# A change to a kernel

A Trainium2 kernel in raw Bass. Each change is traced through the code before it is run; then its result is given, and at the end why.

## The inputs

The reference program's inputs, by name, type and shape:

~~~text
x: float32 [8, 256, 512]
ctx_2048: float32 [8, 256, 512]
L0_xattn_time_decay: float32 [512]
L0_xattn_time_first: float32 [512]
L0_ffn_gate_w: float32 [8, 512]
L0_ffn_w1: float32 [8, 512, 2048]
L0_ffn_b1: float32 [8, 2048]
L0_ffn_w2: float32 [8, 2048, 512]
L0_ffn_b2: float32 [8, 512]
~~~

## The kernel

This version passes the check below. Parts that the changes do not touch are left out, as marked.

~~~python
from contextlib import ExitStack
import concourse.bass as bass
from concourse import mybir
P = 128
F32 = mybir.dt.float32
F16 = mybir.dt.float16
BF16 = mybir.dt.bfloat16
I32 = mybir.dt.int32
U32 = mybir.dt.uint32
ALU = mybir.AluOpType
ACT = mybir.ActivationFunctionType
AX_X = mybir.AxisListType.X
AX_XY = mybir.AxisListType.XY
LN_EPS = 1e-5
LAG_STATES = 1
LAG_INVERSE = 2
LAG_RATIO = 3
LAG_TURN_Y = 6
LAG_RESIDUAL = 7
# ... lines 20 to 25 stand in the diff
        eng.wait_ge(sem, value)
def wkv_moe_kernel(nc, x, ctx_in, time_decay, time_first, gate_w, w1, b1, w2, b2, out):
    B, T, C = x.shape
    E, _, DFF = w1.shape
    TOPK = 2
    N = B * T
    TILES = N // P
    CT = C // P
    GB = 4
    GT = GB * P
    NG = TILES // GB
    RB = GT // T
    SEG = T + 1
    FC = 512
    FT = FC // P
# ... lines 41 to 46 stand in the diff
    out_v = out.rearrange("b t c -> (b t) c").rearrange("(n p) c -> p n c", p=P)
    with ExitStack() as ctx:
        def sb(name, shape, dt):
            return ctx.enter_context(nc.sbuf_tensor(name, shape, dt))
        def sem(name):
            return ctx.enter_context(nc.semaphore(name))
        xa = sb("xa", [P, TILES, C], F32)
        xh = sb("xh", [P, CT, N], F16)
        xl = sb("xl", [P, CT, N], F16)
        stage1 = sb("stage1", [P, CT, FC], F32)
        stage2 = sb("stage2", [P, FT, C], F32)
        ident = sb("ident", [P, P], F32)
        ones = sb("ones", [P, P], F32)
        rows = sb("rows", [P, P], F32)
        b1rows = sb("b1rows", [P, P], F32)
        gate_rows = sb("gate_rows", [E, C], F32)
# ... lines 63 to 70 stand in the diff
        b1T = sb("b1T", [P, E, DFF // P], F32)
        gT = sb("gT", [P, CT, E], F32)
        gres = sb("gres", [P, 2, CT, E], F32)
# ... lines 74 to 84 left out
        logits = sb("logits", [P, TILES, E], F32)
        tot = sb("tot", [P, E], F32)
        top = sb("top", [P, 8], F32)
        topi = sb("topi", [P, 8], U32)
        topf = sb("topf", [P, 8], F32)
        iota = sb("iota", [P, E], F32)
        pick = sb("pick", [P, TOPK, E], F32)
        lsel = sb("lsel", [P, TOPK, TILES], F32)
        lmax = sb("lmax", [P, TILES], F32)
        lexp = sb("lexp", [P, TOPK, TILES], F32)
# ... lines 95 to 113 stand in the diff
        TP = CT * RB * SEG
# ... lines 115 to 129 stand in the diff
        WS = CT * FC
        w1h = yb[:, 0:2 * WS].rearrange("p (a k f) -> p a k f", a=2, k=CT)
        w1l = yb[:, 2 * WS:4 * WS].rearrange("p (a k f) -> p a k f", a=2, k=CT)
        w2h = yb[:, 4 * WS:6 * WS].rearrange("p (a k f) -> p a k f", a=2, k=FT)
        w2l = yb[:, 6 * WS:8 * WS].rearrange("p (a k f) -> p a k f", a=2, k=FT)
        vb = arena_v[:, :].bitcast(F16)
        HS = NB * FT * GT
        hh = vb[:, 0:HS].rearrange("p (n k t) -> p n k t", n=NB, k=FT)
        hl = vb[:, HS:2 * HS].rearrange("p (n k t) -> p n k t", n=NB, k=FT)
        g32 = arena_t[:, 0:FT * GT].rearrange("p (k t) -> p k t", k=FT)
        b2b = arena_t[:, TU:TU + TOPK * C].rearrange("p (k c) -> p k c", k=TOPK)
        bt = arena_t[:, TU + TOPK * C:TU + 2 * TOPK * C].rearrange("p (k c) -> p k c", k=TOPK)
        ps = ctx.enter_context(nc.psum_tensor("ps", [P, 8, 512], F32))
        psK = [ps[:, 0, :], ps[:, 1, :]]
        psV = [ps[:, 2, :], ps[:, 3, :]]
        psY = ps[:, 4, :]
        psX = [ps[:, 5, :], ps[:, 6, :]]
# ... lines 147 to 158 stand in the diff
        d_out = sem("d_out")
        c_pool = sem("c_pool")
        c_id = sem("c_id")
        c_cols = sem("c_cols")
        c_rowsT = sem("c_rowsT")
# ... lines 164 to 169 stand in the diff
        bn_done = sem("bn_done")
        mv_ready = sem("mv_ready")
        lnv_done = sem("lnv_done")
        rstd_ready = sem("rstd_ready")
        nmr_ready = sem("nmr_ready")
# ... lines 175 to 181 stand in the diff
        sv_ready = sem("sv_ready")
        s1_ready = sem("s1_ready")
        num_done = sem("num_done")
        den_done = sem("den_done")
        lnd_done = sem("lnd_done")
        r_ready = sem("r_ready")
        y_done = sem("y_done")
# ... lines 189 to 201 left out
        rt = sem("rt")
        top_ready = sem("top_ready")
        l_ready = sem("l_ready")
        lexp_ready = sem("lexp_ready")
        rw_ready = sem("rw_ready")
        rwd_ready = sem("rwd_ready")
# ... lines 208 to 214 stand in the diff
        w2h_ready = sem("w2h_ready")
        w2l_ready = sem("w2l_ready")
        up_mm = sem("up_mm")
        g_ready = sem("g_ready")
        hh_ready = sem("hh_ready")
        hl_ready = sem("hl_ready")
        down_mm = sem("down_mm")
# ... lines 222 to 225 left out
        STEPS = TILES + LAG_LOGIT
# ... lines 227 to 233 stand in the diff
                    if more:
                        early(c + par + 1, 1 - par)
                    up(c + par, par, 1)
                    down(c + par, par, 0)
                    if more:
                        prepare(c + par + 1, 1 - par)
                    if eng is pe_engine:
                        with eng.Fori(1, NB - 1) as n:
                            up(c + par, par, n + 1)
                            down(c + par, par, n)
                    else:
                        for n in range(1, NB - 1):
                            up(c + par, par, n + 1)
                            down(c + par, par, n)
# ... lines 248 to 256 stand in the diff
        @block.sync
        def _(sp):
            for t in range(GB):
                sp.dma_start(xa[:, t, :], x_v[:, t, :]).then_inc(d_x0[t], 16)
            for g in range(NG):
                if g >= 1:
# ... lines 263 to 281 stand in the diff
                load_chunk(0, j, j)
            with sp.Fori(0, CPE) as j:
                load_chunk(1, j, j + CPE)
            with sp.Fori(0, TILES) as t:
                sp.wait_ge(acc_done, t + NCH * TILES + 1)
# ... lines 287 to 289 left out
        def _(pool):
# ... lines 291 to 294 left out
            nc.gpsimd.memset(ones[:, :], 1.0).then_inc(c_pool, 1)
# ... lines 296 to 298 left out
            nc.gpsimd.memset(mask[:, :].rearrange("p (b n) -> p b n", n=SEG)[:, :, 0:2], 0.0).then_inc(c_pool, 1)
# ... lines 300 to 322 stand in the diff
                nc.gpsimd.tensor_scalar(x2n[:, t % 2, :], xa[:, t, :], nm[:, t:t + 1], rs2[:, t:t + 1],
                                        ALU.add, ALU.mult).then_inc(x2n_ready, 1)
            for s in range(STEPS):
                if at(s, LAG_RATIO) is not None:
                    ratio(at(s, LAG_RATIO))
# ... lines 328 to 334 stand in the diff
                for k in range(TOPK):
                    nc.gpsimd.tensor_tensor(bt[:, k, :], b2b[:, k, :], rw[:, k, bass.ds(t, 1)].broadcast_to([P, C]),
                                            ALU.mult).then_inc(b2_step, 1)
                pool.wait_ge(b2_step, t * 3 + 2)
                nc.gpsimd.tensor_tensor(bt[:, 0, :], bt[:, 0, :], bt[:, 1, :], ALU.add).then_inc(b2_step, 1)
# ... lines 340 to 344 left out
        def _(act):
# ... lines 346 to 358 left out
            def first_norm(t):
                g, j = divmod(t, GB)
                act.wait_ge(nmr_ready, g + 1)
                nc.scalar.activation(kn[:, g, j, :], xa[:, t, :], ACT.Identity,
                                     scale=rstd[:, t:t + 1], bias=nmr[:, t:t + 1]).then_inc(kn_ready, 1)
            def keys(u):
# ... lines 365 to 374 stand in the diff
                    wait(act, sq_done, t)
                    nc.scalar.activation(junk, xa[:, t, :], ACT.Square,
                                         bias=nm[:, t:t + 1], accum_out=ssq[:, t:t + 1]).then_inc(sq_done, 1)
# ... lines 378 to 399 left out
            act.wait_ge(c_cols, 1)
# ... lines 401 to 407 stand in the diff
                if at(s, LAG_SPLIT) is not None:
                    high(at(s, LAG_SPLIT))
                variance_and_inverse(at(s, LAG_RESIDUAL), at(s, LAG_INVERSE))
                g, j = s // GB + 1, s % GB
                if g < NG:
                    if j == 0:
                        first_rstd(g)
                    if j == 1 or j == 2:
                        first_norm(g * GB + 2 * (j - 1))
                        first_norm(g * GB + 2 * (j - 1) + 1)
            act.wait_ge(l_ready, 1)
            nc.scalar.activation(lexp[:, :, :], lsel[:, :, :], ACT.Exp, scale=1.0 / X_SCALE).then_inc(lexp_ready, 1)
            nc.scalar.preload_act_table(ACT.Gelu_apprx_tanh)
# ... lines 421 to 446 stand in the diff
                j = t % GB
                wait(dve, mv_ready, t - GB + 1)
# ... lines 449 to 452 left out
            def minus_mean(g):
                dve.wait_ge(rstd_ready, g + 1)
                nc.vector.scalar_tensor_tensor(nmr[:, g * GB:(g + 1) * GB], mv[:, g * GB:(g + 1) * GB, 0], -1.0,
# ... lines 456 to 474 stand in the diff
                                               accum_out=sm[:, t:t + 1]).then_inc(x1_ready, 1)
                dve.wait_ge(x1_ready, t + 1)
                nc.vector.tensor_scalar(nm[:, t:t + 1], sm[:, t:t + 1], -1.0 / C, None, ALU.mult).then_inc(nm_ready, 1)
# ... lines 478 to 491 left out
            dve.wait_ge(c_rowsT, 1)
# ... lines 493 to 505 stand in the diff
                nc.vector.tensor_copy(b1T[:, :, :].rearrange("p e f -> p (e f)"), psM[:, 128:256]).then_inc(c_ready, 1)
# ... lines 507 to 540 left out
            def link(ins):
                step[0] += 1
                ins.then_inc(rt, 1)
                dve.wait_ge(rt, step[0])
# ... lines 545 to 547 left out
            link(nc.vector.max(top[:, :], tot[:, :]))
            nc.vector.max_index(topi[:, :], top[:, :], tot[:, :]).then_inc(top_ready, 1)
# ... lines 550 to 635 stand in the diff
                    dve.wait_ge(down_mm, (c + 1) * TILES + tile + 1)
                    dve.wait_ge(b2_done, tile + 1)
                    dve.wait_ge(acc_done, c * TILES + tile + 1)
                    xt = xa[:, bass.ds(tile, 1), :].rearrange("p a c -> p (a c)")
# ... lines 640 to 648 stand in the diff
            pe.wait_ge(d_rows, 32)
# ... lines 650 to 657 left out
            def turn_k(u):
# ... lines 659 to 662 left out
                for t in range(GB):
                    last = nc.tensor.transpose(psK[j % 2][:, t * P:(t + 1) * P], kn[:, g, t, j * P:(j + 1) * P],
                                               ident[:, :])
                last.then_inc(kT_ready, 1)
            def turn_v(u):
                g, j = divmod(u, CT)
                if j == 0:
                    pe.wait_ge(d_v[g], 16)
                wait(pe, v_used, u - 1)
                for t in range(GB):
                    last = nc.tensor.transpose(psV[j % 2][:, t * P:(t + 1) * P], vn[:, g * GB + t, j * P:(j + 1) * P],
                                               ident[:, :])
                last.then_inc(vT_ready, 1)
# ... lines 676 to 715 left out
            pe.wait_ge(lg_done, TILES)
            nc.tensor.matmul(psM[:, 128:128 + TILES * E], ones[:, :], logits[:, :, :].rearrange("p t e -> p (t e)"),
                             start=True, stop=True).then_inc(tot_mm, 1)
# ... lines 719 to 741 stand in the diff
                pe.wait_ge(hl_ready, c * (NB * FT) + n * FT + FT)
                for t in range(GB):
                    pe.wait_ge(acc_done, (c + 1) * TILES + n * GB + t - 1)
                    for f in range(FT):
                        hid_h = hh[:, bass.ds(n, 1), f, t * P:(t + 1) * P].rearrange("p a t -> p (a t)")
                        hid_l = hl[:, bass.ds(n, 1), f, t * P:(t + 1) * P].rearrange("p a t -> p (a t)")
                        nc.tensor.matmul(psB[t % 2], hid_h, w2h[:, par, f, :], start=(f == 0), stop=False)
                        nc.tensor.matmul(psB[t % 2], hid_h, w2l[:, par, f, :], start=False, stop=False)
# ... lines 750 to 756 stand in the diff
def kernel(**inputs):
# ... lines 758 to 763 left out
    for name in _INS:
        a = _np.ascontiguousarray(inputs[name])
        arrays[f"in_{name}_dram"] = a
        args.append(nc.dram_tensor(f"in_{name}_dram", a.shape, _mybir.dt.from_np(a.dtype), kind="ExternalInput").ap())
    for i, (shape, dtype) in enumerate(_OUTS):
        dt = _mybir.dt.from_np(_np.dtype(dtype))
        args.append(nc.dram_tensor(f"out_{i}_dram", shape, dt, kind="ExternalOutput").ap())
# ... lines 771 to 773 left out
~~~

## The check

Each version is built for the chip and then run in the instruction-level simulator with its race detector on. The run must end, and the outputs must be finite and agree with the reference within bounds. A version can fail by a data race, a semaphore race, a deadlock, NaN or inf, wrong values, a read of memory that it has not written, or a refusal by the build. The simulator fills memory that was never written with NaN and refuses most reads of bytes that still belong to an earlier tile.

## Change 1, to the kernel above

~~~diff
--- before.py
+++ after.py
@@ -20,6 +20,7 @@
 LAG_NORM = 8
 LAG_SPLIT = 9
 LAG_LOGIT = 10
+U_MAX = 80.0
 X_SCALE = 1024.0
 def wait(eng, sem, value):
     if not (isinstance(value, int) and value <= 0):
@@ -41,6 +42,7 @@
     CPE = DFF // FC
     NCH = TOPK * CPE
     NB = N // GT
+    HID, W2, NS = FT, FT + 1, FT + 2
     assert NB == 4 and FT == 4 and CT == 4 and GB == 4 and C == 512 and NCH % 2 == 0
     x_v = x.rearrange("b t c -> (b t) c").rearrange("(n p) c -> p n c", p=P)
     v_v = ctx_in.rearrange("b t c -> (b t) c").rearrange("(n p) c -> p n c", p=P)
@@ -63,8 +65,10 @@
         cols = sb("cols", [P, 2 * CT], F32)
         edec = sb("edec", [P, CT], F32)
         dcol = sb("dcol", [P, CT], F32)
-        um = sb("um", [P, CT], F32)
-        nup = sb("nup", [P, CT], F32)
+        bonus = sb("bonus", [P, CT], F32)
+        half = sb("half", [P, CT], F32)
+        minus_half = sb("minus_half", [P, CT], F32)
+        ebonus = sb("ebonus", [P, CT], F32)
         mask = sb("mask", [P, RB * SEG], F32)
         decay = sb("decay", [P, CT, RB * SEG], F32)
         eps = sb("eps", [P, 1], F32)
@@ -95,19 +99,18 @@
         lsum = sb("lsum", [P, TILES], F32)
         linv = sb("linv", [P, TILES], F32)
         rw = sb("rw", [P, TOPK, TILES], F32)
-        ptmp = sb("ptmp", [P, TILES, E], F32)
-        b1tmp = sb("b1tmp", [P, DFF // P, E], F32)
+        ptmp = sb("ptmp", [P, TOPK, TILES, E], F32)
+        b1tmp = sb("b1tmp", [P, TOPK, DFF // P, E], F32)
         b1c = sb("b1c", [P, TOPK, DFF // P], F32)
         mb = sb("mb", [P, TOPK], F32)
         mb2 = sb("mb2", [P, NCH], F32)
-        mx = sb("mx", [P, NCH, 2], F32)
-        q = sb("q", [P, NCH, 3], F32)
-        eb = sb("eb", [P, 2, 3], I32)
-        eh = sb("eh", [P, 2, 3], I32)
-        ei = sb("ei", [P, 2, 3], I32)
-        scale = sb("scale", [P, 2, 3], F32)
-        descale = sb("descale", [P, 2, 3], F32)
-        gsc = sb("gsc", [P, 2], F32)
+        mx = sb("mx", [P, NCH, NS], F32)
+        q = sb("q", [P, NCH, NS], F32)
+        mq = sb("mq", [P, NCH], F32)
+        eb = sb("eb", [P, 2, NS], I32)
+        scale = sb("scale", [P, 2, NS], F32)
+        descale = sb("descale", [P, 2, NS], F32)
+        gsc = sb("gsc", [P, 2, FT], F32)
         bias = sb("bias", [P, 2, FT], F32)
         rwc = sb("rwc", [P, NCH, TILES], F32)
         rwd = sb("rwd", [P, 2, TILES], F32)
@@ -115,15 +118,13 @@
         TU = CT * GT
         arena_y = sb("arena_y", [P, NG * TU], F32)
         arena_v = sb("arena_v", [P, NG * TU], F32)
-        arena_t = sb("arena_t", [P, 2 * TU + 2 * TP], F32)
+        arena_t = sb("arena_t", [P, TU + 3 * TP], F32)
         arena_s = sb("arena_s", [P, 3 * C], F32)
         kn = arena_y[:, :].rearrange("p (g t c) -> p g t c", g=NG, t=GB)
         yT = arena_y[:, :].rearrange("p (g k n) -> p g k n", g=NG, k=CT)
         vn = arena_v[:, :].rearrange("p (n c) -> p n c", c=C)
         ek = arena_t[:, 0:TU].rearrange("p (k n) -> p k n", k=CT)
-        ekv = arena_t[:, TU:2 * TU].rearrange("p (k n) -> p k n", k=CT)
-        s1 = arena_t[:, 2 * TU:2 * TU + TP].rearrange("p (k n) -> p k n", k=CT)
-        sv = arena_t[:, 2 * TU + TP:2 * TU + 2 * TP].rearrange("p (k n) -> p k n", k=CT)
+        s1, eav, sv = [arena_t[:, TU + i * TP:TU + (i + 1) * TP].rearrange("p (k n) -> p k n", k=CT) for i in range(3)]
         x2n = arena_s[:, 0:2 * C].rearrange("p (a c) -> p a c", a=2)
         junk = arena_s[:, 2 * C:3 * C]
         yb = arena_y[:, :].bitcast(F16)
@@ -147,12 +148,13 @@
         psM = ps[:, 7, :]
         psA = [ps[:, n, :] for n in range(FT)]
         psB = [ps[:, 4, :], ps[:, 5, :]]
-        psS = ps[:, 6, 0:3]
+        psS = ps[:, 6, 0:NS]
         d_x0 = [sem(f"d_x0_{t}") for t in range(GB)]
         d_x = [sem(f"d_x{g}") for g in range(1, NG)]
         d_v = [sem(f"d_v{g}") for g in range(NG)]
         d_rows = sem("d_rows")
         d_gate = sem("d_gate")
+        d_w1f = [sem(f"d_w1f{f}") for f in range(FT)]
         d_w1 = sem("d_w1")
         d_w2 = sem("d_w2")
         d_b2 = sem("d_b2")
@@ -164,6 +166,7 @@
         c_edec = sem("c_edec")
         c_dcol = sem("c_dcol")
         c_dve = sem("c_dve")
+        c_bonus = sem("c_bonus")
         c_gateT = sem("c_gateT")
         c_g3 = sem("c_g3")
         c_ready = sem("c_ready")
@@ -175,7 +178,7 @@
         kn_ready = sem("kn_ready")
         kT_ready = sem("kT_ready")
         vT_ready = sem("vT_ready")
-        ek_ready = sem("ek_ready")
+        k1_ready = sem("k1_ready")
         keys_ready = sem("keys_ready")
         sv_in = sem("sv_in")
         v_used = sem("v_used")
@@ -208,7 +211,10 @@
         mx_done = sem("mx_done")
         q_ready = sem("q_ready")
         sum_ready = sem("sum_ready")
-        sc_step = sem("sc_step")
+        eb_ready = sem("eb_ready")
+        de_ready = sem("de_ready")
+        gsc_ready = sem("gsc_ready")
+        bias_ready = sem("bias_ready")
         sc_ready = sem("sc_ready")
         w1h_ready = sem("w1h_ready")
         w1l_ready = sem("w1l_ready")
@@ -227,7 +233,7 @@
         def at(s, lag):
             return s - lag if 0 <= s - lag < TILES else None
         pe_engine = nc.tensor
-        def walk_chunks(eng, up, down, early, prepare):
+        def walk_chunks(eng, up, down, early, prepare, start):
             def pair(c, last):
                 for par in range(2):
                     more = not (last and par == 1)
@@ -248,9 +254,7 @@
                     if more:
                         up(c + par + 1, 1 - par, 0)
                     down(c + par, par, NB - 1)
-            early(0, 0)
-            prepare(0, 0)
-            up(0, 0, 0)
+            start()
             with eng.Fori(0, NCH // 2 - 1) as i:
                 pair(2 * i, False)
             pair(NCH - 2, True)
@@ -263,19 +267,24 @@
                     sp.dma_start(xa[:, g * GB:(g + 1) * GB, :], x_v[:, g * GB:(g + 1) * GB, :]).then_inc(d_x[g - 1], 16)
                 sp.dma_start(vn[:, g * GB:(g + 1) * GB, :], v_v[:, g * GB:(g + 1) * GB, :]).then_inc(d_v[g], 16)
             sp.wait_ge(top_ready, 1)
-            picked = [sp.value_load(topi[0:1, k:k + 1], min_val=0, max_val=E - 1) for k in range(TOPK)]
+            picked = [sp.value_load(topi[0:1, 0:1], min_val=0, max_val=E - 1)]
+            def w1_part(k, j):
+                return w1[bass.ds(picked[k], 1), :, bass.ds(j * FC, FC)].rearrange("e (k p) f -> p (e k) f", p=P)
+            def w2_part(k, j):
+                return w2[bass.ds(picked[k], 1), bass.ds(j * FC, FC), :].rearrange("e (k p) d -> p (e k) d", p=P)
             def load_chunk(k, j, c):
-                wait(sp, w1h_ready, c)
-                wait(sp, w1l_ready, c)
-                sp.dma_start(stage1[:, :, :],
-                             w1[bass.ds(picked[k], 1), :, bass.ds(j * FC, FC)]
-                             .rearrange("e (k p) f -> p (e k) f", p=P)).then_inc(d_w1, 16)
-                wait(sp, w2h_ready, c)
-                wait(sp, w2l_ready, c)
-                sp.dma_start(stage2[:, :, :],
-                             w2[bass.ds(picked[k], 1), bass.ds(j * FC, FC), :]
-                             .rearrange("e (k p) d -> p (e k) d", p=P)).then_inc(d_w2, 16)
-            load_chunk(0, 0, 0)
+                sp.wait_ge(w1h_ready, c * FT)
+                sp.wait_ge(w1l_ready, c * FT)
+                sp.dma_start(stage1[:, :, :], w1_part(k, j)).then_inc(d_w1, 16)
+                sp.wait_ge(w2h_ready, c)
+                sp.wait_ge(w2l_ready, c)
+                sp.dma_start(stage2[:, :, :], w2_part(k, j)).then_inc(d_w2, 16)
+            for f in range(FT):
+                sp.dma_start(stage1[:, :, f * P:(f + 1) * P],
+                             w1[bass.ds(picked[0], 1), :, f * P:(f + 1) * P]
+                             .rearrange("e (k p) f -> p (e k) f", p=P)).then_inc(d_w1f[f], 16)
+            sp.dma_start(stage2[:, :, :], w2_part(0, 0)).then_inc(d_w2, 16)
+            picked.append(sp.value_load(topi[0:1, 1:2], min_val=0, max_val=E - 1))
             for k in range(TOPK):
                 sp.dma_start(b2b[:, k, :], b2[bass.ds(picked[k], 1), :].broadcast_to([P, C])).then_inc(d_b2, 16)
             with sp.Fori(1, CPE) as j:
@@ -300,23 +309,22 @@
             nc.gpsimd.memset(s1.rearrange("p k (b n) -> p (k b) n", n=SEG)[:, :, 0:1], 1.0).then_inc(c_pool, 1)
             for e in range(E):
                 nc.gpsimd.memset(iota[:, e:e + 1], float(e)).then_inc(c_pool, 1)
-            def shifted(buf, j):
-                return buf[:, j, :].rearrange("p (b n) -> p b n", n=SEG)[:, :, 0:T]
-            def sums(u):
+            def rows_of(buf, j):
+                return buf[:, j, :].rearrange("p (b n) -> p b n", n=T)
+            def padded(buf, j):
+                return buf[:, j, :].rearrange("p (b n) -> p b n", n=SEG)
+            def denominator(u):
                 j = u % CT
-                pool.wait_ge(sv_ready, u + 1)
-                num = ekv[:, j, :].rearrange("p (b n) -> p b n", n=T)
-                nc.gpsimd.tensor_tensor(num, num, shifted(sv, j), ALU.add).then_inc(num_done, 1)
                 pool.wait_ge(s1_ready, u + 1)
-                den = ek[:, j, :].rearrange("p (b n) -> p b n", n=T)
-                nc.gpsimd.tensor_tensor(den, den, shifted(s1, j), ALU.add).then_inc(den_done, 1)
+                nc.gpsimd.tensor_tensor(rows_of(ek, j), rows_of(ek, j), padded(s1, j)[:, :, 0:T],
+                                        ALU.add).then_inc(den_done, 1)
             def ratio(u):
                 g, j = divmod(u, CT)
                 pool.wait_ge(r_ready, u + 1)
                 pool.wait_ge(num_done, u + 1)
                 if j == 0:
                     pool.wait_ge(kT_ready, g * CT + CT)
-                nc.gpsimd.tensor_tensor(yT[:, g, j, :], ekv[:, j, :], ek[:, j, :], ALU.mult).then_inc(y_done, 1)
+                nc.gpsimd.tensor_tensor(rows_of(yT[:, g], j), padded(eav, j)[:, :, 1:SEG], rows_of(ek, j), ALU.mult).then_inc(y_done, 1)
             def second_norm(t):
                 pool.wait_ge(rs2_ready, t + 1)
                 wait(pool, x2T_ready, t - 1)
@@ -328,7 +336,7 @@
                 if at(s, LAG_NORM) is not None:
                     second_norm(at(s, LAG_NORM))
                 if at(s, LAG_STATES) is not None:
-                    sums(at(s, LAG_STATES))
+                    denominator(at(s, LAG_STATES))
             pool.wait_ge(rw_ready, 1)
             pool.wait_ge(d_b2, 16 * TOPK)
             with pool.Fori(0, TILES) as t:
@@ -365,10 +373,10 @@
                 j = u % CT
                 act.wait_ge(kT_ready, u + 1)
                 wait(act, y_done, u - CT + 1)
-                nc.scalar.activation(ek[:, j, :], psK[j % 2], ACT.Exp, bias=um[:, j:j + 1]).then_inc(ek_ready, 1)
                 nc.scalar.activation(s1[:, j, :].rearrange("p (b n) -> p b n", n=SEG)[:, :, 1:SEG],
                                      psK[j % 2].rearrange("p (b n) -> p b n", n=T), ACT.Exp,
-                                     bias=nup[:, j:j + 1]).then_inc(keys_ready, 1)
+                                     bias=minus_half[:, j:j + 1]).then_inc(k1_ready, 1)
+                nc.scalar.activation(ek[:, j, :], psK[j % 2], ACT.Exp, bias=half[:, j:j + 1]).then_inc(keys_ready, 1)
             def variance_and_inverse(t, u):
                 if t is not None:
                     act.wait_ge(nm_ready, t + 1)
@@ -401,7 +409,8 @@
             nc.scalar.activation(edec[:, :], cols[:, 0:CT], ACT.Exp).then_inc(c_edec, 1)
             act.wait_ge(c_edec, 1)
             nc.scalar.activation(dcol[:, :], edec[:, :], ACT.Exp, scale=-1.0).then_inc(c_dcol, 1)
-            act.wait_ge(c_dve, 2)
+            act.wait_ge(c_bonus, 3)
+            nc.scalar.activation(ebonus[:, :], bonus[:, :], ACT.Exp).then_inc(c_bonus, 1)
             for s in range(STEPS):
                 if at(s, 0) is not None:
                     keys(at(s, 0))
@@ -421,26 +430,51 @@
             def early(c, par):
                 pass
             def prepare(c, par):
-                act.wait_ge(sc_ready, c + 1)
-                wait(act, up_mm, (c - 1) * NB * FT)
-                nc.scalar.activation(w1h[:, par, :, :], stage1[:, :, :], ACT.Identity,
-                                     scale=scale[:, par, 0:1]).then_inc(w1h_ready, 1)
-                wait(act, down_mm, c * TILES)
+                act.wait_ge(up_mm, (c - 1) * (NB * FT) + 1)
+                act.wait_ge(sc_ready, c + NS)
+                for f in range(FT):
+                    high_w1(par, f)
+                act.wait_ge(down_mm, c * TILES)
+                high_w2(par)
+            def high_w1(par, f):
+                nc.scalar.activation(w1h[:, par, :, f * P:(f + 1) * P], stage1[:, :, f * P:(f + 1) * P],
+                                     ACT.Identity, scale=scale[:, par, f:f + 1]).then_inc(w1h_ready, 1)
+            def high_w2(par):
                 nc.scalar.activation(w2h[:, par, :, :], stage2[:, :, :], ACT.Identity,
-                                     scale=scale[:, par, 1:2]).then_inc(w2h_ready, 1)
+                                     scale=scale[:, par, W2:W2 + 1]).then_inc(w2h_ready, 1)
             def up(c, par, n):
+                if isinstance(n, int) and n == 0:
+                    act.wait_ge(gsc_ready, c + FT)
+                    act.wait_ge(bias_ready, c + 1)
                 for f in range(FT):
                     u = c * (NB * FT) + n * FT + f
                     act.wait_ge(up_mm, u + 1)
                     wait(act, hl_ready, u - FT + 1)
-                    nc.scalar.activation(g32[:, f, :], psA[f], ACT.Gelu_apprx_tanh,
-                                         scale=gsc[:, par:par + 1],
-                                         bias=bias[:, par, f:f + 1]).then_inc(g_ready, 1)
+                    gelu(par, f)
                     act.wait_ge(g_ready, u + 1)
                     act.wait_ge(down_mm, c * TILES + n * GB + GB)
-                    nc.scalar.activation(hh[:, bass.ds(n, 1), f, :].rearrange("p a t -> p (a t)"), g32[:, f, :],
-                                         ACT.Identity, scale=scale[:, par, 2:3]).then_inc(hh_ready, 1)
-            walk_chunks(act, up, lambda c, par, n: None, early, prepare)
+                    high_hidden(par, n, f)
+            def gelu(par, f):
+                nc.scalar.activation(g32[:, f, :], psA[f], ACT.Gelu_apprx_tanh, scale=gsc[:, par, f:f + 1],
+                                     bias=bias[:, par, f:f + 1]).then_inc(g_ready, 1)
+            def high_hidden(par, n, f):
+                nc.scalar.activation(hh[:, n, f, :], g32[:, f, :], ACT.Identity,
+                                     scale=scale[:, par, HID:HID + 1]).then_inc(hh_ready, 1)
+            def start():
+                for f in range(FT):
+                    act.wait_ge(sc_ready, f + 1)
+                    high_w1(0, f)
+                act.wait_ge(bias_ready, 1)
+                for f in range(FT):
+                    act.wait_ge(gsc_ready, f + 1)
+                    act.wait_ge(up_mm, f + 1)
+                    gelu(0, f)
+                    act.wait_ge(sc_ready, HID + 1)
+                    act.wait_ge(g_ready, f + 1)
+                    high_hidden(0, 0, f)
+                act.wait_ge(sc_ready, W2 + 1)
+                high_w2(0)
+            walk_chunks(act, up, lambda c, par, n: None, early, prepare, start)
         @block.vector
         def _(dve):
             def statistics(t):
@@ -456,19 +490,25 @@
                                                rstd[:, g * GB:(g + 1) * GB], ALU.mult, ALU.mult).then_inc(nmr_ready, 1)
             def states(u):
                 j = u % CT
-                dve.wait_ge(keys_ready, u + 1)
+                dve.wait_ge(k1_ready, u + 1)
                 dve.wait_ge(vT_ready, u + 1)
                 vt = psV[j % 2].rearrange("p (b n) -> p b n", n=T)
+                s13 = s1[:, j, :].rearrange("p (b n) -> p b n", n=SEG)
+                eav3 = eav[:, j, :].rearrange("p (b n) -> p b n", n=SEG)
                 sv3 = sv[:, j, :].rearrange("p (b n) -> p b n", n=SEG)
-                s13 = s1[:, j, :].rearrange("p (b n) -> p b n", n=SEG)
-                nc.vector.tensor_copy(sv3[:, :, 0], vt[:, :, 0]).then_inc(sv_in, 1)
-                nc.vector.tensor_tensor(sv3[:, :, 1:SEG], s13[:, :, 1:SEG], vt, ALU.mult).then_inc(sv_in, 1)
-                nc.vector.tensor_tensor(ekv[:, j, :], ek[:, j, :], psV[j % 2], ALU.mult).then_inc(v_used, 1)
-                dve.wait_ge(sv_in, 2 * u + 2)
-                nc.vector.tensor_tensor_scan(sv[:, j, :], decay[:, j, :], sv[:, j, :], 0.0,
-                                             ALU.mult, ALU.add).then_inc(sv_ready, 1)
+                nc.vector.tensor_copy(eav3[:, :, 0], vt[:, :, 0]).then_inc(sv_in, 1)
+                nc.vector.tensor_tensor(eav3[:, :, 1:SEG], s13[:, :, 1:SEG], vt, ALU.mult).then_inc(v_used, 1)
+                dve.wait_ge(v_used, u + 1)
                 nc.vector.tensor_tensor_scan(s1[:, j, :], decay[:, j, :], s1[:, j, :], 0.0,
                                              ALU.mult, ALU.add).then_inc(s1_ready, 1)
+                dve.wait_ge(sv_in, u + 1)
+                nc.vector.tensor_tensor_scan(sv[:, j, :], decay[:, j, :], eav[:, j, :], 0.0,
+                                             ALU.mult, ALU.add).then_inc(sv_ready, 1)
+                dve.wait_ge(sv_ready, u + 1)
+                if u == 0:
+                    dve.wait_ge(c_bonus, 4)
+                nc.vector.scalar_tensor_tensor(eav3[:, :, 1:SEG], eav3[:, :, 1:SEG], ebonus[:, j:j + 1],
+                                               sv3[:, :, 0:T], ALU.mult, ALU.add).then_inc(num_done, 1)
             def residual(t):
                 dve.wait_ge(yT_ready, t + 1)
                 nc.vector.scalar_tensor_tensor(xa[:, t, :], psY, 1.0, xa[:, t, :], ALU.mult, ALU.add,
@@ -493,13 +533,15 @@
             nc.vector.tensor_copy(cols[:, :], psM[:, 0:2 * CT]).then_inc(c_cols, 1)
             minus_mean(0)
             dve.wait_ge(c_cols, 1)
-            nc.vector.tensor_scalar(um[:, :], cols[:, CT:2 * CT], 0.0, None, ALU.min).then_inc(c_dve, 1)
-            nc.vector.tensor_scalar(nup[:, :], cols[:, CT:2 * CT], 0.0, -1.0, ALU.max, ALU.mult).then_inc(c_dve, 1)
+            nc.vector.tensor_scalar(bonus[:, :], cols[:, CT:2 * CT], U_MAX, -U_MAX, ALU.min, ALU.max).then_inc(c_bonus, 1)
+            dve.wait_ge(c_bonus, 1)
+            nc.vector.tensor_scalar(half[:, :], bonus[:, :], 0.5, None, ALU.mult).then_inc(c_bonus, 1)
+            nc.vector.tensor_scalar(minus_half[:, :], bonus[:, :], -0.5, None, ALU.mult).then_inc(c_bonus, 1)
             dve.wait_ge(c_pool, 6 + E)
             dve.wait_ge(c_dcol, 1)
             for j in range(CT):
                 nc.vector.tensor_scalar(decay[:, j, :], mask[:, :], dcol[:, j:j + 1], None, ALU.mult).then_inc(c_dve, 1)
-            dve.wait_ge(c_dve, 2 + CT)
+            dve.wait_ge(c_dve, CT)
             def gate_parts():
                 dve.wait_ge(c_gateT, 1)
                 nc.vector.tensor_copy(gT[:, :, :], psM[:, 64:64 + CT * E].rearrange("p (k e) -> p k e", k=CT)).then_inc(c_g3, 1)
@@ -550,86 +592,145 @@
             dve.wait_ge(top_ready, 1)
             link(nc.vector.tensor_copy(topf[:, :], topi[:, :]))
             for k in range(TOPK):
-                link(nc.vector.tensor_scalar(pick[:, k, :], iota[:, :], topf[:, k:k + 1], None, ALU.is_equal))
+                nc.vector.tensor_scalar(pick[:, k, :], iota[:, :], topf[:, k:k + 1], None, ALU.is_equal).then_inc(rt, 1)
+            step[0] += TOPK
+            dve.wait_ge(rt, step[0])
             for k in range(TOPK):
-                link(nc.vector.tensor_tensor(b1tmp[:, :, :], b1T[:, :, :].rearrange("p e f -> p f e"),
-                                             pick[:, k:k + 1, :].broadcast_to([P, DFF // P, E]), ALU.mult))
-                link(nc.vector.tensor_reduce(b1c[:, k, :], b1tmp[:, :, :], AX_X, ALU.add))
-                link(nc.vector.tensor_reduce(mb[:, k:k + 1], b1c[:, k, :], AX_X, ALU.max, apply_absolute_value=True))
-                link(nc.vector.tensor_tensor(mb[:, k:k + 1], mb[:, k:k + 1], mb[:, k:k + 1], ALU.mult))
-                link(nc.vector.tensor_scalar(mb2[:, k * CPE:(k + 1) * CPE], mb[:, k:k + 1].broadcast_to([P, CPE]),
-                                             2.0, None, ALU.mult))
+                nc.vector.tensor_tensor(ptmp[:, k, :, :], logits[:, :, :],
+                                        pick[:, k:k + 1, :].broadcast_to([P, TILES, E]), ALU.mult).then_inc(rt, 1)
+            step[0] += TOPK
+            dve.wait_ge(rt, step[0])
+            link(nc.vector.tensor_reduce(lsel[:, :, :], ptmp[:, :, :, :], AX_X, ALU.add))
+            link(nc.vector.tensor_tensor(lmax[:, :], lsel[:, 0, :], lsel[:, 1, :], ALU.max))
+            for k in range(TOPK):
+                nc.vector.tensor_tensor(lsel[:, k, :], lsel[:, k, :], lmax[:, :], ALU.subtract).then_inc(l_ready, 1)
+            for k in range(TOPK):
+                nc.vector.tensor_tensor(b1tmp[:, k, :, :], b1T[:, :, :].rearrange("p e f -> p f e"),
+                                        pick[:, k:k + 1, :].broadcast_to([P, DFF // P, E]), ALU.mult).then_inc(rt, 1)
+            step[0] += TOPK
+            dve.wait_ge(rt, step[0])
+            link(nc.vector.tensor_reduce(b1c[:, :, :], b1tmp[:, :, :, :], AX_X, ALU.add))
+            def bound_b1():
+                link(nc.vector.tensor_reduce(mb[:, :], b1c[:, :, :], AX_X, ALU.max, apply_absolute_value=True))
+                link(nc.vector.scalar_tensor_tensor(mb[:, :], mb[:, :], 4.0, mb[:, :], ALU.mult, ALU.mult))
+                link(nc.vector.tensor_copy(mb2[:, :].rearrange("p (k c) -> p k c", k=TOPK),
+                                           mb[:, :].rearrange("p (k c) -> p k c", c=1).broadcast_to([P, TOPK, CPE])))
             def router_weights():
-                for k in range(TOPK):
-                    link(nc.vector.tensor_tensor(ptmp[:, :, :], logits[:, :, :],
-                                                 pick[:, k:k + 1, :].broadcast_to([P, TILES, E]), ALU.mult))
-                    link(nc.vector.tensor_reduce(lsel[:, k, :], ptmp[:, :, :], AX_X, ALU.add))
-                link(nc.vector.tensor_tensor(lmax[:, :], lsel[:, 0, :], lsel[:, 1, :], ALU.max))
-                link(nc.vector.tensor_tensor(lsel[:, 0, :], lsel[:, 0, :], lmax[:, :], ALU.subtract))
-                nc.vector.tensor_tensor(lsel[:, 1, :], lsel[:, 1, :], lmax[:, :], ALU.subtract).then_inc(l_ready, 1)
                 dve.wait_ge(lexp_ready, 1)
                 link(nc.vector.tensor_tensor(lsum[:, :], lexp[:, 0, :], lexp[:, 1, :], ALU.add))
                 link(nc.vector.reciprocal(linv[:, :], lsum[:, :]))
-                link(nc.vector.tensor_tensor(rw[:, 0, :], lexp[:, 0, :], linv[:, :], ALU.mult))
-                nc.vector.tensor_tensor(rw[:, 1, :], lexp[:, 1, :], linv[:, :], ALU.mult).then_inc(rw_ready, 1)
-                dve.wait_ge(rw_ready, 1)
                 for k in range(TOPK):
-                    for c in range(k * CPE, (k + 1) * CPE):
-                        nc.vector.tensor_copy(rwc[:, c, :], rw[:, k, :]).then_inc(rt, 1)
-                        step[0] += 1
+                    nc.vector.tensor_tensor(rw[:, k, :], lexp[:, k, :], linv[:, :], ALU.mult).then_inc(rw_ready, 1)
+                dve.wait_ge(rw_ready, TOPK)
+                for k in range(TOPK):
+                    nc.vector.tensor_copy(rwc[:, k * CPE:(k + 1) * CPE, :],
+                                          rw[:, k:k + 1, :].broadcast_to([P, CPE, TILES])).then_inc(rt, 1)
+                step[0] += TOPK
                 dve.wait_ge(rt, step[0])
+            def scales(lo, hi, par, summed):
+                dve.wait_ge(sum_ready, summed)
+                nc.vector.tensor_scalar(eb[:, par, lo:hi], psS[:, lo:hi].bitcast(I32), 1, 0x7F800000,
+                                        ALU.logical_shift_right, ALU.bitwise_and).then_inc(eb_ready, 1)
+                dve.wait_ge(eb_ready, summed)
+                nc.vector.tensor_scalar(scale[:, par, lo:hi].bitcast(I32), eb[:, par, lo:hi], -1.0,
+                                        float((268 - 64) << 23), ALU.mult, ALU.add).then_inc(sc_ready, 1)
+                return nc.vector.tensor_scalar(descale[:, par, lo:hi].bitcast(I32), eb[:, par, lo:hi],
+                                               float((64 - 14) << 23), None, ALU.add)
+            def undo_up(lo, hi, par):
+                return nc.vector.tensor_scalar(gsc[:, par, lo:hi], descale[:, par, lo:hi], 1.0 / X_SCALE, None, ALU.mult)
+            def low_w1(c, par, f):
+                dve.wait_ge(w1h_ready, c * FT + f + 1)
+                nc.vector.scalar_tensor_tensor(w1l[:, par, :, f * P:(f + 1) * P], stage1[:, :, f * P:(f + 1) * P],
+                                               scale[:, par, f:f + 1], w1h[:, par, :, f * P:(f + 1) * P],
+                                               ALU.mult, ALU.subtract).then_inc(w1l_ready, 1)
+            def low_w2(c, par):
+                dve.wait_ge(w2h_ready, c + 1)
+                nc.vector.scalar_tensor_tensor(w2l[:, par, :, :], stage2[:, :, :], scale[:, par, W2:W2 + 1],
+                                               w2h[:, par, :, :], ALU.mult, ALU.subtract).then_inc(w2l_ready, 1)
+            def copy_bias(c, par):
+                nc.vector.tensor_copy(bias[:, par, :], b1c[:, :, :].rearrange("p k f -> p (k f)")
+                                      [:, bass.ds(c * FT, FT)]).then_inc(bias_ready, 1)
+            def bound_tile(f):
+                dve.wait_ge(d_w1f[f], 16)
+                nc.vector.tensor_reduce(mx[:, 0, f:f + 1], stage1[:, :, f * P:(f + 1) * P], AX_XY, ALU.max,
+                                        apply_absolute_value=True).then_inc(mx_done, 1)
+                dve.wait_ge(mx_done, f + 1)
+                nc.vector.scalar_tensor_tensor(q[:, 0, f:f + 1], mx[:, 0, f:f + 1], 2.0, mx[:, 0, f:f + 1],
+                                               ALU.mult, ALU.mult).then_inc(q_ready, 1)
+            def scale_tile(f):
+                scales(f, f + 1, 0, f + 1).then_inc(de_ready, 1)
+                dve.wait_ge(de_ready, f + 1)
+                undo_up(f, f + 1, 0).then_inc(gsc_ready, 1)
+            def start():
+                copy_bias(0, 0)
+                bound_tile(0)
+                scale_tile(0)
+                for f in range(1, FT):
+                    bound_tile(f)
+                    low_w1(0, 0, f - 1)
+                    scale_tile(f)
+                low_w1(0, 0, FT - 1)
+                bound_b1()
+                dve.wait_ge(q_ready, FT)
+                nc.vector.tensor_reduce(mq[:, 0:1], q[:, 0, 0:FT], AX_X, ALU.max).then_inc(mx_done, 1)
+                dve.wait_ge(mx_done, FT + 1)
+                nc.vector.scalar_tensor_tensor(q[:, 0, HID:HID + 1], mq[:, 0:1], 2.0 * C * CT, mb2[:, 0:1],
+                                               ALU.mult, ALU.add).then_inc(q_ready, 1)
+                scales(HID, HID + 1, 0, HID + 1).then_inc(de_ready, 1)
+                dve.wait_ge(d_w2, 16)
+                nc.vector.tensor_reduce(mx[:, 0, W2:W2 + 1], stage2[:, :, :], AX_XY, ALU.max,
+                                        apply_absolute_value=True).then_inc(mx_done, 1)
+                dve.wait_ge(mx_done, FT + 2)
+                nc.vector.scalar_tensor_tensor(q[:, 0, W2:W2 + 1], mx[:, 0, W2:W2 + 1], 2.0, mx[:, 0, W2:W2 + 1],
+                                               ALU.mult, ALU.mult).then_inc(q_ready, 1)
+                router_weights()
+                up(0, 0, 0)
+                scales(W2, NS, 0, NS).then_inc(de_ready, 1)
+                dve.wait_ge(de_ready, NS)
+                low_w2(0, 0)
             def early(c, par):
-                dve.wait_ge(d_w1, c * 16 + 16)
-                nc.vector.tensor_reduce(mx[:, bass.ds(c, 1), 0], stage1[:, :, :], AX_XY, ALU.max,
+                dve.wait_ge(d_w1, c * 16)
+                count = FT + 2 + (c - 1) * 3
+                nc.vector.tensor_reduce(mx[:, bass.ds(c, 1), 0:FT].rearrange("p a c -> p (a c)"),
+                                        stage1[:, :, :].rearrange("p k (f u) -> p f k u", f=FT), AX_XY, ALU.max,
                                         apply_absolute_value=True).then_inc(mx_done, 1)
                 dve.wait_ge(d_w2, c * 16 + 16)
-                nc.vector.tensor_reduce(mx[:, bass.ds(c, 1), 1], stage2[:, :, :], AX_XY, ALU.max,
+                nc.vector.tensor_reduce(mx[:, bass.ds(c, 1), W2], stage2[:, :, :], AX_XY, ALU.max,
                                         apply_absolute_value=True).then_inc(mx_done, 1)
-                dve.wait_ge(mx_done, c * 3 + 2)
-                mc = mx[:, bass.ds(c, 1), :].rearrange("p a c -> p (a c)")
-                nc.vector.tensor_tensor(q[:, bass.ds(c, 1), 0:2].rearrange("p a c -> p (a c)"), mc, mc,
-                                        ALU.mult).then_inc(mx_done, 1)
-                dve.wait_ge(mx_done, c * 3 + 3)
-                nc.vector.scalar_tensor_tensor(q[:, bass.ds(c, 1), 2], q[:, bass.ds(c, 1), 0], 2.0 * C * CT,
+                dve.wait_ge(mx_done, count + 2)
+                def columns(buf, lo, hi):
+                    return buf[:, bass.ds(c, 1), lo:hi].rearrange("p a c -> p (a c)")
+                count_q = NS + (c - 1) * 3
+                nc.vector.scalar_tensor_tensor(columns(q, 0, FT), columns(mx, 0, FT), 2.0, columns(mx, 0, FT),
+                                               ALU.mult, ALU.mult).then_inc(q_ready, 1)
+                nc.vector.scalar_tensor_tensor(columns(q, W2, NS), columns(mx, W2, NS), 2.0, columns(mx, W2, NS),
+                                               ALU.mult, ALU.mult).then_inc(q_ready, 1)
+                dve.wait_ge(q_ready, count_q + 1)
+                nc.vector.tensor_reduce(mq[:, bass.ds(c, 1)], columns(q, 0, FT), AX_X, ALU.max).then_inc(mx_done, 1)
+                dve.wait_ge(mx_done, count + 3)
+                nc.vector.scalar_tensor_tensor(columns(q, HID, HID + 1), mq[:, bass.ds(c, 1)], 2.0 * C * CT,
                                                mb2[:, bass.ds(c, 1)], ALU.mult, ALU.add).then_inc(q_ready, 1)
             def prepare(c, par):
-                def row(buf):
-                    return buf[:, par, :]
-                def small(k, ins):
-                    ins.then_inc(sc_step, 1)
-                    dve.wait_ge(sc_step, c * SMALL + k)
-                SMALL = 8
-                dve.wait_ge(sum_ready, c + 1)
-                wait(dve, g_ready, c * NB * FT - NB * FT)
-                wait(dve, hl_ready, c * NB * FT - NB * FT)
-                nc.vector.tensor_copy(bias[:, par, :], b1c[:, :, :].rearrange("p k f -> p (k f)")
-                                      [:, bass.ds(c * FT, FT)]).then_inc(sc_step, 1)
-                small(2, nc.vector.tensor_scalar(row(eb), psS.bitcast(I32), 23, None, ALU.logical_shift_right))
-                small(3, nc.vector.tensor_scalar(row(eh), row(eb), 129.0, None, ALU.add))
-                small(4, nc.vector.tensor_scalar(row(eb), row(eh), 1, None, ALU.logical_shift_right))
-                small(5, nc.vector.tensor_scalar(row(ei), row(eb), -1.0, 268.0, ALU.mult, ALU.add))
-                small(6, nc.vector.tensor_scalar(row(scale).bitcast(I32), row(ei), 23, None, ALU.logical_shift_left))
-                small(7, nc.vector.tensor_scalar(row(eh), row(eb), -14.0, None, ALU.add))
-                small(8, nc.vector.tensor_scalar(row(descale).bitcast(I32), row(eh), 23, None, ALU.logical_shift_left))
-                nc.vector.tensor_scalar(gsc[:, par:par + 1], descale[:, par, 0:1], 1.0 / X_SCALE, None,
-                                        ALU.mult).then_inc(sc_ready, 1)
-                dve.wait_ge(w1h_ready, c + 1)
-                nc.vector.scalar_tensor_tensor(w1l[:, par, :, :], stage1[:, :, :], scale[:, par, 0:1],
-                                               w1h[:, par, :, :], ALU.mult, ALU.subtract).then_inc(w1l_ready, 1)
-                dve.wait_ge(w2h_ready, c + 1)
-                nc.vector.scalar_tensor_tensor(w2l[:, par, :, :], stage2[:, :, :], scale[:, par, 1:2],
-                                               w2h[:, par, :, :], ALU.mult, ALU.subtract).then_inc(w2l_ready, 1)
+                dve.wait_ge(g_ready, (c - 1) * (NB * FT) + 1)
+                dve.wait_ge(hl_ready, (c - 1) * (NB * FT) + 1)
+                copy_bias(c, par)
+                scales(0, NS, par, c + NS).then_inc(de_ready, 1)
+                dve.wait_ge(de_ready, c + NS)
+                undo_up(0, FT, par).then_inc(gsc_ready, 1)
+                for f in range(FT):
+                    low_w1(c, par, f)
+                low_w2(c, par)
             def up(c, par, n):
                 for f in range(FT):
                     dve.wait_ge(hh_ready, c * (NB * FT) + n * FT + f + 1)
                     nc.vector.scalar_tensor_tensor(hl[:, bass.ds(n, 1), f, :].rearrange("p a t -> p (a t)"),
-                                                   g32[:, f, :], scale[:, par, 2:3],
+                                                   g32[:, f, :], scale[:, par, HID:HID + 1],
                                                    hh[:, bass.ds(n, 1), f, :].rearrange("p a t -> p (a t)"),
                                                    ALU.mult, ALU.subtract).then_inc(hl_ready, 1)
             def down(c, par, n):
                 if n == 0:
                     nc.vector.tensor_scalar(rwd[:, par, :], rwc[:, bass.ds(c, 1), :].rearrange("p a c -> p (a c)"),
-                                            descale[:, par, 1:2], descale[:, par, 2:3], ALU.mult, ALU.mult).then_inc(rwd_ready, 1)
+                                            descale[:, par, HID:HID + 1], descale[:, par, W2:W2 + 1], ALU.mult, ALU.mult).then_inc(rwd_ready, 1)
                     dve.wait_ge(rwd_ready, c + 1)
                 for t in range(GB):
                     tile = n * GB + t
@@ -640,9 +741,8 @@
                     nc.vector.scalar_tensor_tensor(xt, psB[t % 2],
                                                    rwd[:, par, tile:tile + 1],
                                                    xt, ALU.mult, ALU.add).then_inc(acc_done, 1)
-            router_weights()
             dve.sem_inc(acc_done, TILES)
-            walk_chunks(dve, up, down, early, prepare)
+            walk_chunks(dve, up, down, early, prepare, start)
         @block.tensor
         def _(pe):
             pe.wait_ge(c_id, 1)
@@ -719,23 +819,36 @@
             def early(c, par):
                 pass
             def prepare(c, par):
-                pe.wait_ge(q_ready, c + 1)
+                pe.wait_ge(q_ready, NS + c * 3)
                 nc.tensor.matmul(psS, ones[:, :], q[:, bass.ds(c, 1), :].rearrange("p a c -> p (a c)"),
                                  start=True, stop=True).then_inc(sum_ready, 1)
+            def sum_one(col):
+                pe.wait_ge(q_ready, col + 1)
+                nc.tensor.matmul(psS[:, col:col + 1], ones[:, :], q[:, 0, col:col + 1],
+                                 start=True, stop=True).then_inc(sum_ready, 1)
+            def up_tile(par, n, f):
+                def tokens(part, k):
+                    return part[:, k, bass.ds(n * GT, GT)]
+                for k in range(CT):
+                    a_h = w1h[:, par, k, f * P:(f + 1) * P]
+                    a_l = w1l[:, par, k, f * P:(f + 1) * P]
+                    nc.tensor.matmul(psA[f], a_h, tokens(xh, k), start=(k == 0), stop=False)
+                    nc.tensor.matmul(psA[f], a_h, tokens(xl, k), start=False, stop=False)
+                    last = nc.tensor.matmul(psA[f], a_l, tokens(xh, k), start=False, stop=(k == CT - 1))
+                last.then_inc(up_mm, 1)
             def up(c, par, n):
                 if isinstance(n, int) and n == 0:
-                    pe.wait_ge(w1l_ready, c + 1)
-                def tokens(part, k):
-                    return part[:, k, bass.ds(n * GT, GT)]
+                    pe.wait_ge(w1l_ready, c * FT + FT)
                 for f in range(FT):
                     wait(pe, g_ready, c * (NB * FT) + n * FT + f - FT + 1)
-                    for k in range(CT):
-                        a_h = w1h[:, par, k, f * P:(f + 1) * P]
-                        a_l = w1l[:, par, k, f * P:(f + 1) * P]
-                        nc.tensor.matmul(psA[f], a_h, tokens(xh, k), start=(k == 0), stop=False)
-                        nc.tensor.matmul(psA[f], a_h, tokens(xl, k), start=False, stop=False)
-                        last = nc.tensor.matmul(psA[f], a_l, tokens(xh, k), start=False, stop=(k == CT - 1))
-                    last.then_inc(up_mm, 1)
+                    up_tile(par, n, f)
+            def start():
+                sum_one(0)
+                for f in range(FT):
+                    sum_one(f + 1)
+                    pe.wait_ge(w1l_ready, f + 1)
+                    up_tile(0, 0, f)
+                sum_one(W2)
             def down(c, par, n):
                 if isinstance(n, int) and n == 0:
                     pe.wait_ge(w2l_ready, c + 1)
@@ -750,7 +863,7 @@
                         last = nc.tensor.matmul(psB[t % 2], hid_l, w2h[:, par, f, :], start=False, stop=(f == FT - 1))
                     last.then_inc(down_mm, 1)
             pe.sem_inc(down_mm, TILES)
-            walk_chunks(pe, up, down, early, prepare)
+            walk_chunks(pe, up, down, early, prepare, start)
 _INS = ['x', 'ctx_2048', 'L0_xattn_time_decay', 'L0_xattn_time_first', 'L0_ffn_gate_w', 'L0_ffn_w1', 'L0_ffn_b1',
         'L0_ffn_w2', 'L0_ffn_b2']
 _OUTS = [((8, 256, 512), 'float32')]
~~~

### Trace

1. Hunks in order.
- Constants: `U_MAX`; `HID, W2, NS = FT, FT + 1, FT + 2`, so 4, 5, 6.
- Buffers: `um`/`nup` become `bonus`, `half`, `minus_half`, `ebonus`; `ptmp`/`b1tmp` gain TOPK; `mx`, `q`, `eb`, `scale`, `descale` widen to NS; `mq` is new; `gsc` becomes [2, FT].
- `arena_t` is resized; `ekv` goes, `eav` comes, and `s1` moves to offset TU.
- `psS` is six columns of bank 6.
- Semaphores: `d_w1f`, `c_bonus`, `k1_ready`, `eb_ready`, `de_ready`, `gsc_ready`, `bias_ready` are added; `ek_ready` and `sc_step` go.
- `walk_chunks` takes `start`. SP loads the first w1 in four parts.
- Pool: `sums` becomes `denominator`; `ratio` reads `eav`.
- ACT: `keys` writes s1 first, then ek; FFN preparation goes tile by tile.
- DVE: `states` is rewritten, and so are routing, scales, `start`, `early`, `prepare`.
- PE: `sum_one`, `up_tile`, `start`.

2. Space in `arena_t`. SEG = 257, RB = 2 (T = 256), so TP = 4·2·257 = 2056 and TU = 2048. Old size is 2·2048 + 2·2056 = 8208 floats; new is 2048 + 3·2056 = 8216. `bt` ends at TU + 2048 = 4096, inside. Growth is small, so no sum is needed.

3. Bonus constants. DVE makes `bonus` (c_bonus 1), waits for 1, then makes `half` and `minus_half` (2, 3). ACT runs `act.wait_ge(c_bonus, 3)`, writes `ebonus` (4), and DVE has `dve.wait_ge(c_bonus, 4)` at u = 0 before its scalar use. That wait precedes nothing ACT needs for keys(0), so there is no cycle.

4. `states(0)` on DVE. It waits for `k1_ready` 1 and `vT_ready` 1, copies v0 into eav column 0, writes eav 1:257 from s1·v (v_used 1), waits for v_used 1, then scans s1 in place (s1_ready 1). The product therefore reads s1 before the scan overwrites it. The sv scan waits `sv_in` and follows `v_used`; the combining op waits `sv_ready`. Algebra: the numerator is e^u·e^(k−u/2)·v plus state, and the denominator is e^(k+u/2) plus state, which is consistent. One PSUM input each time.

5. Who orders ek? ACT in `keys(u)` now issues the s1 activation with `.then_inc(k1_ready, 1)` and after it `nc.scalar.activation(ek[:, j, :], ... bias=half...).then_inc(keys_ready, 1)`. Pool's `denominator(u)` has one wait, `pool.wait_ge(s1_ready, u + 1)`, then reads and writes `rows_of(ek, j)`.

6. Following u = 0 backwards from Pool: s1_ready 1 comes from the DVE scan, which stands behind v_used 1, k1_ready 1 and vT_ready 1. k1_ready 1 is the completion of ACT's first activation; the ek activation is issued after it and can still be running when k1_ready reaches 1. Before the change DVE waited `keys_ready`, incremented by the second of the two activations, so s1_ready covered ek. That cover has been removed with the line `dve.wait_ge(keys_ready, u + 1)`.

7. Could another path restore it? vT_ready 1 comes from `turn_v(0)` on PE, whose printed waits are `d_v[0]` and v_used. `turn_k` has waits in left-out lines, likely on keys_ready to free psK, but key 0 itself waits for kT_ready 1 from turn_k(0), so turn_k(0) cannot depend on key 0 being finished. The Pool loop body shows `second_norm`, `ratio`, `denominator`; at s = 1 only `denominator(0)` is live. No printed wait orders the ek write of ACT before Pool's read and write of the same bytes. In time, ACT's 512-element activation would usually finish under DVE's product and scan, but nothing printed guarantees it. From the printed waits this is likely an unordered RAW and WAW pair on ek[:, 0, :].

8. Later units: at u = 4, ACT waits `y_done` 1 before rewriting s1 and ek of slot 0, and `ratio(0)` needs num_done 1 and r_ready 1, so reuse of eav and ek is ordered. For u = 4 the new ek write against `denominator(4)` may have the same gap as u = 0.

9. Routing. Previously lsel[:, 0] was linked and only the second subtract incremented `l_ready`. Now the loop gives each k `.then_inc(l_ready, 1)`, reaching 2. ACT's line lies outside every hunk: `act.wait_ge(l_ready, 1)`, followed by an Exp over `lsel[:, :, :]`. The first subtract's completion meets it, while the k = 1 subtract may be running in place on lsel[:, 1, :]. The Trainium skill's architecture page says engines run in parallel and meet only through semaphores; nothing else orders this pair. A second race.

10. Router weights likewise: `.then_inc(rw_ready, 1)` occurs for both k, while Pool keeps `pool.wait_ge(rw_ready, 1)`. Pool's first pass at t = 0 reads rw[:, 1, 0] for k = 1. The intervening `d_b2` wait concerns a DMA started after top_ready and does not depend on rw. A third unordered pair, though Pool's k = 0 multiply makes it slow to meet.

11. FFN start counters. Bank 6: PE's `sum_one(1)` needs q_ready 2, which DVE gives after its psS read of column 0 (it waited eb_ready 1). `sum_one(4)` needs 5, given after scale_tile(3); `sum_one(5)` needs 6, after scales(HID). So PE writes and DVE reads in bank 6 do not overlap. Each sum is a lone start/stop matmul, so clearing the bits does no harm.

12. Deadlock in start. PE does sum_one(f+1) before waiting w1l_ready f+1; DVE does bound_tile(f), low_w1(f−1), scale_tile(f). For f = 1: q 2, then w1l 1, then sum_ready 2, all supplied. After tile 3, w1l 4, q 5, sum 5, then q 6, lexp, and up(0,0,0) waits hh_ready 1 to 4 from ACT, whose gelu waits gsc and up_mm, which are supplied. sum_one(5) follows PE's tile 3, and scales(W2) waits sum_ready 6. It proceeds.

13. Chunk 1: q_ready needed is 6 + 3 = 9, and early gives 3; sum_ready, sc_ready, de_ready reach 7 = c + NS; gsc_ready 5 = c + FT; bias_ready 2; mx_done goes 6, 8, 9 against count + 2 = 8 and count + 3 = 9. `d_w1` is 16·c, since chunk 0 uses d_w1f. These agree. Row NCH − 1 = 2·CPE − 1 is the last, with the same strides.

14. Weighing. The counters of the FFN agree and the algebra holds. Three consumers lost ordering: Pool on ek (first met, at u = 0, every schedule lacks the edge), ACT on lsel, and Pool on rw. Wrong values from a stale lsel are possible, but a detector meets the unordered accesses earlier. The forecast is a data race, first on `ek` between ACT's second key activation and Pool's `denominator`.

Verdict before the run: it fails with a data race (chance of passing: 4 in 100).

### Result

The version failed with a data race.

~~~text
RaceCondition: Single-core race (core 0)
READ(arena_t) without proper synchronization with prior op WRITE(arena_t) which is Activation instruction #19, but this READ is only synchronized with Activation instructions through #18.
Prior Instruction I-419 : ACT Activation out=[dt.float32@arena_t_set+512:[[8216, 128], [1, 512]]] in=[dt.float32@ps_set+512:[[4096, 128], [1, 512]], dt.float32@half_set+1:[[4, 128], [1, 1]], 1, 0] func=ActivationFunctionType.Exp  update:S[keys_ready]++1
Current Instruction I-217 :  PL TensorTensor wait:S[s1_ready]>=2 out=[dt.float32@arena_t_set+512:[[8216, 128], [1, 512]]] in=[dt.float32@arena_t_set+512:[[8216, 128], [1, 512]], dt.float32@arena_t_set+2562:[[8216, 128], [257, 2], [1, 256]]] op=AluOpType.add  update:S[den_done]++1
~~~

## Trying a fix

Steps 5 and 6 found it; offset 512 and `s1_ready` 2 make it `denominator(1)`, not u = 0. ACT #19, `keys_ready`, follows the covered #18. Pool is given that count directly. Steps 9 and 10's slips, `l_ready` and `rw_ready`, are mended to TOPK.

~~~diff
--- before.py
+++ after.py
@@ -316,4 +316,5 @@
             def denominator(u):
                 j = u % CT
+                pool.wait_ge(keys_ready, u + 1)
                 pool.wait_ge(s1_ready, u + 1)
                 nc.gpsimd.tensor_tensor(rows_of(ek, j), rows_of(ek, j), padded(s1, j)[:, :, 0:T],
@@ -338,5 +339,5 @@
                 if at(s, LAG_STATES) is not None:
                     denominator(at(s, LAG_STATES))
-            pool.wait_ge(rw_ready, 1)
+            pool.wait_ge(rw_ready, TOPK)
             pool.wait_ge(d_b2, 16 * TOPK)
             with pool.Fori(0, TILES) as t:
@@ -425,5 +426,5 @@
                         first_norm(g * GB + 2 * (j - 1))
                         first_norm(g * GB + 2 * (j - 1) + 1)
-            act.wait_ge(l_ready, 1)
+            act.wait_ge(l_ready, TOPK)
             nc.scalar.activation(lexp[:, :, :], lsel[:, :, :], ACT.Exp, scale=1.0 / X_SCALE).then_inc(lexp_ready, 1)
             nc.scalar.preload_act_table(ACT.Gelu_apprx_tanh)
~~~

`keys_ready` u + 1 is the completion of unit u's `ek` activation, so Pool reads it landed. Both subtracts and both weight products are now counted: two increments each against TOPK = 2. ACT issues the key pair without waiting for `denominator(u)`, so no cycle arises. The FFN counters, recounted for `start` and chunk 1, agree. What remains is a fault hidden behind the first, in left-out lines or in the new exponent arithmetic. Chance of passing: 77 in 100.

The patched version passed the check.

The run confirms that the patched version ends with right values and no reported race; it was not run on a chip. The patch cures the fault. Its `keys_ready` wait gives up no part of the change and no safe overlap: DVE can still start on `s1` before `ek` is complete, and Pool waits for both. The `l_ready` and `rw_ready` hunks close gaps that the printed lines show, but no run tested either alone.

## Why change 1 failed

Of the first engine's work, a semaphore reached by a chain of engines orders only what that engine had completed when it let the chain start; a later instruction of that engine is covered only where its own count, or a later one (a signal behind an explicit drain included), is waited for on some path to the reader. The message's wording and the architecture page of the Trainium skill, by which engines meet only through semaphores, give the rule. In the passing kernel DVE waited for the second of ACT's two key activations, so its scan's count covered both.

On a chip the edge is missing as well. The skill's costs put 512 elements at about 706 ns on ACT, against a 512-element product (about 691 ns) plus a 514-element scan on DVE, so ACT would usually finish first. Harm is possible but unsettled, and not run.

The trace in hindsight. Steps 5 and 6 decided it, finding the pair of engines and the lost cover.

Step 14, "first met, at u = 0": the message names u = 1. Step 7 excluded another path for u = 0 from printed waits only; left-out lines hold part of the DVE order, so why u = 0 was not reported is open. Step 8's "the same gap as u = 0" compares with that open case. Step 7's "likely on keys_ready" is a guess over left-out lines.

Steps 9 and 10 named further races on `lsel` and `rw`. The failing run stopped before them, and the patched version closes both, so neither was seen by itself. The counts in steps 2 and 11 to 13 recompute.

To carry over. When a change lets a consumer start after an earlier instruction of an engine than before, check every other engine that relied on that consumer's semaphore to cover the instructions no longer waited for.
